# A change to a kernel

A Trainium2 kernel in raw Bass. Each change is traced through the code before it is run; then its result is given, and at the end why.

## The inputs

From the reference program:

~~~python
kernel_name = 'mk_adaln_d1_jaxref_r8_ac5a52'
~~~

The reference program's inputs, by name, type and shape:

~~~text
L0_attn_x: float32 [4, 1024, 128]
L0_attn_omega: float32 [64, 64]
L0_attn_wq: float32 [1024, 128]
L0_attn_wk: float32 [1024, 128]
L0_attn_wv: float32 [1024, 128]
L0_attn_wo: float32 [128, 1024]
L0_attn_bo: float32 [128]
L0_ffn_wg: float32 [128, 8]
L0_ffn_w1: float32 [8, 128, 512]
L0_ffn_b1: float32 [8, 512]
L0_ffn_w2: float32 [8, 512, 128]
L0_ffn_b2: float32 [8, 128]
L0_c: float32 [4, 128]
L0_wmod: float32 [128, 768]
~~~

## The kernel

This version passes the check below. Parts that the changes do not touch are left out, as marked.

~~~python
from contextlib import ExitStack
import concourse.bass as bass
from concourse import mybir
F32 = mybir.dt.float32
F32R = mybir.dt.float32r
BF16 = mybir.dt.bfloat16
I32 = mybir.dt.int32
U32 = mybir.dt.uint32
ALU = mybir.AluOpType
ACT = mybir.ActivationFunctionType
AX = mybir.AxisListType.X
P = 128
def build(nc, x, omega, wq, wk, wv, wo, bo, wg, w1, b1, w2, b2, cond, wmod, out):
    B, S, D = x.shape
# ... lines 15 to 17 left out
    NP = H // 2
    E, _, HID = w1.shape
    KH = HID // P
    N = B * S
    NCH = N // P
    CPB = S // P
    CAP = (2 * N + E - 1) // E
    NSL = E * CAP // P
    TPE = CAP // P
    GS = 4
    NG = NSL // GS
    RW = D + 3
    BLANK = 8
    VW = DH + 1
    HALF = P // 2
# ... lines 33 to 37 left out
    with ExitStack() as ctx:
# ... lines 39 to 41 left out
        def sem(name):
            if name not in sems:
                sems[name] = ctx.enter_context(nc.semaphore(name))
            return sems[name]
# ... lines 46 to 56 left out
        ident = sb("ident", [P, P])
        causal = sb("causal", [P, P])
        within = sb("within", [P, 4, HALF])
        sa_col = sb("sa_col", [P, B + 1])
        ca_col = sb("ca_col", [P, B + 1])
# ... lines 62 to 67 left out
        b1_col = sb("b1_col", [P, E * KH])
# ... lines 69 to 77 left out
        blank = [sb(f"blank{i}", [P, BLANK, RW]) for i in range(2)]
# ... lines 79 to 82 left out
        psum = [ctx.enter_context(nc.psum_tensor(f"bank{i}", [P, 512], F32)) for i in range(8)]
# ... lines 84 to 113 left out
        def attention():
            with ExitStack() as tmp:
# ... lines 116 to 142 left out
                sgn = tsb("sgn", [P, B * D])
                mag = tsb("mag", [P, B * D])
# ... lines 145 to 160 left out
                om_blk = tsb("om_blk", [P, P])
                omT_blk = tsb("omT_blk", [P, P])
                c_nat = tsb("c_nat", [B, D])
                c_sig = tsb("c_sig", [B, D])
                c_silu = tsb("c_silu", [B, D])
                siluT = tsb("siluT", [P, B])
                silu_b = tsb("silu_b", [P, B, P])
                wmod_sb = tsb("wmod_sb", [P, 6 * D])
                b1_nat = tsb("b1_nat", [E * KH, P])
# ... lines 170 to 175 stand in the diff
                TURNS = {0: ["q0", "k0", "pq0", "pk0", "v0"], 1: ["q1", "k1", "pq1", "pk1", "v1"],
                         2: ["tk0", "tk1", "a0", "a2"], 3: ["tq0", "tq1", "a1", "late0", "a3", "late1"],
                         4: ["attT0", "o0", "o2"], 5: ["attT1", "o1", "o3"],
                         6: ["early0", "early1"], 7: ["h2T", "lg", "rank", "wo", "hT"]}
                BANK = {k: b for b, ks in TURNS.items() for k in ks}
                BEFORE = {k: ks[i - 1] for ks in TURNS.values() for i, k in enumerate(ks)}
# ... lines 182 to 185 left out
                def on_steps(eng, step):
                    for c in range(0, CPB):
                        step(c, c // CPB, c % CPB)
                    with eng.Fori(1, B - 1) as b:
# ... lines 190 to 195 left out
                def live(c, ahead=0):
                    return not isinstance(c, int) or 0 <= c + ahead < NCH
                with nc.Block(no_gpsimd_drain=True) as block:
                    @block.tensor
                    def _(pe):
                        def project(kind, c, par):
                            if kind[:-1] == "q":
                                pe.wait_ge(sem(f"v{kind[-1]}_out"), times(c + 1))
                            else:
                                pe.wait_ge(sem(BEFORE[kind] + "_out"), c + 2)
                            o = psum[BANK[kind]][:]
                            w, half = kind[:-1], int(kind[-1])
                            if isinstance(c, int) and c == -1:
                                pe.wait_ge(sem("wT_split"), SPLIT[w] + 2)
                            cols = slice(half * 512, (half + 1) * 512)
                            first = HALF if half and w in ("k", "pk", "v") else 0
                            toks = slice(first, first + P)
                            pe.matmul(o, h_hi[par][:, toks], wT_hi[w][:, cols], start=True, stop=False)
                            pe.matmul(o, h_hi[par][:, toks], wT_lo[w][:, cols], start=False, stop=False)
                            pe.matmul(o, h_lo[par][:, toks], wT_hi[w][:, cols], start=False, stop=True).then_inc(sem(kind + "_in"), 1)
                        def features_T(kind, c, par):
# ... lines 217 to 225 left out
                            for i in range(4):
                                t = half * 4 + i
                                mm = pe.transpose(psum[BANK[kind]][:, i * P:(i + 1) * P], phi[k][par][:, t * P:(t + 1) * P], ident[:])
                            mm.then_inc(sem(kind + "_in"), 1)
                        def score(g, c):
# ... lines 231 to 240 left out
                            for i in range(4):
                                for side in range(2):
                                    for z in range(2):
                                        keys, r, kind = rows_of(z, side), half_rows(z), f"a{2 * g + z}"
                                        mm = pe.matmul(psum[BANK[kind]][keys, i * HALF:(i + 1) * HALF], phiT["k"][r, 4 * g + i, keys],
                                                       phiT["q"][r, 4 * g + i, half_rows(side)], start=True, stop=True)
                                        if i == 3 and side == 1:
                                            mm.then_inc(sem(kind + "_in"), 1)
                        def out(i, z, side):
                            return psum[BANK[f"o{z}"]][half_rows(side), i * VW:(i + 1) * VW]
                        def attend_state(g, c, par, j):
# ... lines 252 to 258 left out
                            for i in range(4):
                                for side in range(1 if j == 0 else 0, 2):
                                    for z in range(2):
                                        r = half_rows(z)
                                        mm = pe.matmul(out(i, z, side), phiT["q"][r, 4 * g + i, half_rows(side)],
                                                       (mid if side else state[par])[r, 4 * g + i, :],
                                                       start=(i == 0), stop=False, skip_group_check=True)
                            mm.then_inc(sem("o_begun"), 1)
                        def attend(g, c, par, j):
# ... lines 268 to 271 left out
                            for i in range(4):
                                for side in range(2):
                                    for z in range(2):
                                        keys = rows_of(z, side)
                                        mm = pe.matmul(out(i, z, side), scores[keys, (2 * g + z) * 4 + i, :],
                                                       v_sb[par][keys, 8 * z + 4 * g + i, :],
                                                       start=(j == 0 and side == 0 and i == 0), stop=(i == 3), skip_group_check=True)
                                        if i == 3 and side == 1:
                                            mm.then_inc(sem(f"o{2 * g + z}_in"), 1)
                        def state_gain(g, c, par, j):
# ... lines 282 to 285 left out
                            for i in range(4):
                                for side in range(2 if j < CPB - 1 else 1):
                                    bank = BANK[f"late{g}" if side else f"early{g}"]
                                    for z in range(2):
                                        toks, h = rows_of(z, side), 2 * (4 * g + i) + z
                                        mm = pe.matmul(psum[bank][half_rows(z), i * VW:(i + 1) * VW],
                                                       phi["k"][par][toks, h * M:(h + 1) * M], v_sb[par][toks, 8 * z + 4 * g + i, :],
                                                       start=True, stop=True)
                            mm.then_inc(sem(f"gain{g}_in"), 1)
                        def attended_T(half, c):
# ... lines 296 to 299 left out
                            for j in range(4):
                                t = half * 4 + j
                                mm = pe.transpose(psum[BANK[kind]][:, j * P:(j + 1) * P],
                                                  att[:, 2 * t:2 * t + 2, :].rearrange("p a b -> p (a b)"), ident[:])
                            mm.then_inc(sem(kind + "_in"), 1)
# ... lines 305 to 322 stand in the diff
                            k, half = WEIGHTS[n]
                            if n >= 4:
                                pe.wait_ge(sem("wT_split"), n - 3)
                            src = w_nat[k[-1]]
                            for j in range(4):
                                t = half * 4 + j
                                o = weight_bank(n)[:, j * P:(j + 1) * P]
                                if k in "qkv":
                                    mm = pe.transpose(o, src[:, t, :], ident[:])
                                else:
                                    mm = pe.matmul(o, src[:, t, :], omT_blk[:], start=True, stop=True)
                            mm.then_inc(sem("wT_filled"), 1)
                        def closing_weights():
                            pe.wait_ge(sem("wo_loaded"), 32)
                            for half in range(2):
                                for j in range(4):
# ... lines 339 to 349 stand in the diff
                            pe.transpose(psum[7][:, 0:P], xn[n][:], ident[:])
                            pe.transpose(psum[7][:, P:P + HALF], xn[n][0:HALF, :], ident[0:HALF, 0:HALF]).then_inc(sem("hT_in"), 1)
                        def opening():
                            pe.wait_ge(sem("ident_ready"), 1)
                            for i in range(16):
                                pe.transpose(psum[7][:, 0:P], ident[:], ident[:])
                            pe.wait_ge(sem("wq_loaded"), 16)
                            weights(0)
# ... lines 358 to 363 stand in the diff
                            project("q0", -1, 0)
                            project("q1", -1, 0)
# ... lines 366 to 389 stand in the diff
                            front, back, tail = live(c, 1), live(c), live(c, -1)
                            last = live(c, -2)
                            if front:
                                pe.wait_ge(sem("h_split"), c + 2)
                                project("q0", c, nxt)
                                project("q1", c, nxt)
                            if last:
                                pe.wait_ge(sem("hT_out"), times(c + 2, NCH))
                                pe.wait_ge(sem("h2_ready"), c - 1)
# ... lines 399 to 404 stand in the diff
                            if tail:
                                attend(1, c - 1, nxt, (j - 1) % CPB)
                            if last:
                                pe.wait_ge(sem("h2T_out"), c - 1)
                                pe.matmul(psum[7][:, 0:E], h2T[:], wg_sb[:], start=True, stop=True).then_inc(sem("lg_in"), 1)
                            if front:
                                project("k0", c, nxt)
                                project("k1", c, nxt)
# ... lines 413 to 420 left out
                                pe.wait_ge(sem("hot_ready"), c - 1)
                                pe.matmul(psum[7][:, 0:2 * E], tri[:], hot[:], start=True, stop=True)
                                pe.matmul(psum[7][:, 2 * E:4 * E], ones[:], hot[:], start=True, stop=True).then_inc(sem("rank_in"), 1)
# ... lines 424 to 429 stand in the diff
                                if last:
                                    pe.wait_ge(sem("rank_out"), c - 1)
                                else:
# ... lines 433 to 435 left out
                                for t in range(NP):
                                    mm = pe.matmul(psum[7][:, 0:D], attT[:, t, :], woT[:, t, :], start=(t == 0), stop=(t == NP - 1))
                                mm.then_inc(sem("wo_in"), 1)
# ... lines 439 to 442 left out
                            if front:
                                project("pk0", c, nxt)
                                project("pk1", c, nxt)
                            if live(c, 2):
# ... lines 447 to 451 left out
                                pe.transpose(psum[7][:, 0:P], xn[par][:], ident[:])
                                pe.transpose(psum[7][:, P:P + HALF], xn[par][0:HALF, :], ident[0:HALF, 0:HALF]).then_inc(sem("hT_in"), 1)
# ... lines 454 to 464 left out
                    def _(act):
# ... lines 466 to 471 left out
                        def exps(k, c, nxt):
                            act.wait_ge(sem(f"p{k}0_out"), c + 2)
                            act.wait_ge(sem(f"p{k}1_out"), c + 2)
                            if k == "q":
                                act.wait_ge(sem("tq1_in"), times(c))
                            else:
                                act.wait_ge(sem("gain1_in"), times(c))
                            act.activation(phi[k][nxt][:], expo[k][:], ACT.Exp).then_inc(sem(f"phi_{k}_ready"), 1)
                        def shift_scale(c, b, j, par):
# ... lines 481 to 484 left out
                            act.activation(h_full[:], psum[7][:, 0:P + HALF], ACT.Identity, bias=sa_col[:, own], scale=ca_col[:, own])
                            act.wait_ge(sem("v1_in"), times(c + 1))
                            apart(act)
                            act.activation(h_hi[par][:], psum[7][:, 0:P + HALF], ACT.Identity, bias=sa_col[:, own],
                                           scale=ca_col[:, own]).then_inc(sem("hT_out"), 1)
                        def values(c, nxt):
                            for half in range(2):
                                act.wait_ge(sem(f"v{half}_in"), c + 2)
                                act.wait_ge(sem("gain1_in"), times(c))
                                act.copy(v_sb[nxt][:, half * 8:half * 8 + 8, 0:DH],
                                         psum[half][:].rearrange("p (h d) -> p h d", d=DH)).then_inc(sem(f"v{half}_out"), 1)
                        def weight_hi(n):
                            k, half = WEIGHTS[n]
                            act.wait_ge(sem("wT_filled"), n + 1)
                            act.copy(by_pairs(wT_hi[k], half), weight_bank(n)[:].rearrange("p (t z m) -> p t z m", z=2, m=M)).then_inc(sem("wT_hi_done"), 1)
# ... lines 500 to 508 stand in the diff
                            act.dma_start(wg_sb[:], wg).then_inc(sem("later_loads"), 16)
                            act.dma_start(bo_b[:], bo.rearrange("(a d) -> a d", a=1).to_broadcast([P, D])).then_inc(sem("later_loads"), 16)
                            act.wait_ge(sem("s_c"), 16)
# ... lines 512 to 540 stand in the diff
                            front, back, tail = live(c, 1), live(c), live(c, -1)
                            def features_T_out(k, half):
                                act.wait_ge(sem(f"t{k}{half}_in"), c + 1)
                                act.activation(phiT[k][:, half * 4:half * 4 + 4, :].rearrange("p a b -> p (a b)"),
                                               psum[BANK[f"t{k}{half}"]][:], ACT.Copy, scale=FEATURE_SCALE).then_inc(sem(f"t{k}{half}_out"), 1)
                            last = live(c, -2)
                            if front:
                                squares("q", c)
                            if last:
                                act.wait_ge(sem("h2T_in"), c - 1)
                                act.copy(h2T[:], psum[7][:, 0:P]).then_inc(sem("h2T_out"), 1)
                            if back:
                                features_T_out("k", 0)
                            if last:
                                act.wait_ge(sem("lg_in"), c - 1)
                                act.copy(lg_now[:], psum[7][:, 0:E]).then_inc(sem("lg_out"), 1)
                            if back:
                                features_T_out("q", 0)
                            if front:
# ... lines 560 to 584 left out
                    def _(dve):
                        def sum_squares(k, c):
                            dve.wait_ge(sem(f"{k}1_out"), c + 2)
                            dve.tensor_reduce(norm[k][:], square[k][:].rearrange("p (h d) -> p h d", d=DH), AX,
                                              ALU.add).then_inc(sem(f"norm_{k}_ready"), 1)
                        def exponent(k, half, c):
# ... lines 591 to 593 left out
                            dve.scalar_tensor_tensor(
                                out=expo[k][:].rearrange("p (t z m) -> p z t m", z=2, m=M)[:, half],
                                in0=norm[k][:, half * 8:half * 8 + 8].unsqueeze(2).to_broadcast([P, 8, M]), scalar=-0.5,
                                in1=psum[half][:].rearrange("p (h m) -> p h m", m=M), op0=ALU.mult, op1=ALU.add)\
                               .then_inc(sem(f"p{k}{half}_out"), 1)
                        def weight_lo(n):
                            k, half = WEIGHTS[n]
                            dve.wait_ge(sem("wT_hi_done"), n + 1)
                            dve.tensor_tensor(by_pairs(wT_lo[k], half), weight_bank(n)[:].rearrange("p (t z m) -> p t z m", z=2, m=M),
                                              by_pairs(wT_hi[k], half).bitcast(F32), ALU.subtract).then_inc(sem("wT_split"), 1)
                        def condition(n):
                            if n == 0:
                                dve.wait_ge(sem("c_exp"), 1)
                                dve.tensor_scalar(c_sig[:], c_sig[:], 1.0, None, ALU.add).then_inc(sem("d_chain"), 1)
                                dve.wait_ge(sem("d_chain"), 1)
                                dve.reciprocal(c_sig[:], c_sig[:]).then_inc(sem("d_chain"), 1)
# ... lines 610 to 646 stand in the diff
                            weight_lo(3)
                            sum_squares("q", -1)
                            weight_lo(4)
                            weight_lo(5)
                            weight_lo(6)
                            sum_squares("k", -1)
                            weight_lo(7)
                            exponent("q", 1, -1)
                            exponent("q", 0, -1)
                            weight_lo(8)
                            weight_lo(9)
# ... lines 658 to 665 stand in the diff
                            nxt = 1 - par
                            front, back, tail = live(c, 1), live(c), live(c, -1)
                            def mask(g):
                                dve.wait_ge(sem(f"a{g}_in"), c + 1)
                                dve.tensor_tensor(scores[:, g * 4:g * 4 + 4, :],
                                                  psum[BANK[f"a{g}"]][:, 0:4 * HALF].rearrange("p (h t) -> p h t", t=HALF),
                                                  within[:], ALU.mult).then_inc(sem(f"a{g}_out"), 1)
                            def normalise(g, c):
                                for z in range(2):
                                    o = psum[BANK[f"o{z}"]][:, 0:4 * VW].rearrange("p (h w) -> p h w", w=VW)
                                    dve.wait_ge(sem(f"o{2 * g + z}_in"), c + 1)
                                    dve.tensor_scalar(den[g][:, z, :].unsqueeze(2), o[:, :, DH:VW], 1e-6, None, ALU.add)\
# ... lines 678 to 682 left out
                                for z in range(2):
                                    o = psum[BANK[f"o{z}"]][:, 0:4 * VW].rearrange("p (h w) -> p h w", w=VW)
                                    dve.tensor_tensor(heads[:, z], o[:, :, 0:DH],
                                                      rden[g][:, z, :].unsqueeze(2).to_broadcast([P, 4, DH]), ALU.mult)\
                                       .then_inc(sem(f"o{2 * g + z}_out"), 1)
                            def state_add(g):
# ... lines 689 to 693 left out
                                if j == 0:
                                    apart(dve)
                                    dve.tensor_scalar(mid[:, pairs, :], early, FEATURE_SCALE, None, ALU.mult).then_inc(done, 1)
                                else:
                                    dve.scalar_tensor_tensor(out=mid[:, pairs, :], in0=early, scalar=FEATURE_SCALE,
                                                             in1=state[par][:, pairs, :], op0=ALU.mult, op1=ALU.add).then_inc(done, 1)
# ... lines 700 to 720 left out
                            def find_places():
                                n = c - 1
                                dve.wait_ge(sem("rank_in"), n)
                                dve.tensor_tensor(place[:], psum[7][:, 0:2 * E], taken[:], ALU.add).then_inc(sem("slot_step"), 1)
                                dve.tensor_tensor(taken[:], psum[7][:, 2 * E:4 * E], taken[:], ALU.add).then_inc(sem("rank_out"), 1)
                            def find_slots():
# ... lines 727 to 731 left out
                                dve.scalar_tensor_tensor(out=place[:], in0=over[:], scalar=float(SKIP), in1=place[:],
                                                         op0=ALU.mult, op1=ALU.add).then_inc(sem("slot_step"), 1)
                                dve.wait_ge(sem("slot_step"), 5 * n - 2)
                                dve.tensor_tensor(place[:], place[:], hot[:], ALU.mult).then_inc(sem("slot_step"), 1)
                                dve.wait_ge(sem("slot_step"), 5 * n - 1)
                                dve.tensor_reduce(slot_f[:], place[:].rearrange("p (k e) -> p k e", e=E), AX, ALU.add).then_inc(sem("slot_step"), 1)
                                dve.wait_ge(sem("slot_step"), 5 * n)
                                dve.tensor_tensor(slot[par][:], slot_f[:], sign[:], ALU.mult).then_inc(sem("slot_ready"), 1)
                            def last_norm(c):
                                n, own = c - 1, slice((B - 1) * D, B * D)
                                dve.wait_ge(sem("wo_out"), c)
                                dve.tensor_tensor(upd[1][:], upd[0][:], ga_b[:, own], ALU.mult).then_inc(sem("norm2_step"), 1)
                                dve.wait_ge(sem("norm2_step"), 3 * c - 2)
                                dve.tensor_tensor(x2_now[:], x_sb[:, n * D:c * D], upd[1][:], ALU.add).then_inc(sem("x2_ready"), 1)
# ... lines 746 to 748 left out
                                dve.tensor_scalar(xn2[:], x2_now[:], mv2[:, 0:1], rs2[:, 0:1], ALU.subtract, ALU.mult).then_inc(sem("norm2_step"), 1)
                                dve.wait_ge(sem("norm2_step"), 3 * c - 1)
                                dve.tensor_tensor(xm2[:], xn2[:], cb_b[:, own], ALU.mult).then_inc(sem("norm2_step"), 1)
# ... lines 752 to 754 left out
                                dve.tensor_tensor(h2_cur[nxt][:, 0:D], xm2[:], sb_b[:, own], ALU.add).then_inc(sem("h2_ready"), 1)
                                dve.wait_ge(sem("w1_in0"), 16)
                                dve.tensor_copy(w1_hi[0], w1_nat[0][:]).then_inc(sem("w1_hi_done"), 1)
                                dve.wait_ge(sem("w1_hi_done"), 1)
                                dve.tensor_tensor(w1_lo[0], w1_nat[0][:], w1_hi[0].bitcast(F32), ALU.subtract).then_inc(sem("w1_split"), 1)
# ... lines 760 to 769 stand in the diff
                                choose()
                            if front:
                                sum_squares("k", c)
                            if last:
                                find_places()
                            if front:
# ... lines 776 to 781 left out
                            if tail:
                                dve.wait_ge(sem("x2_ready"), times(c - 1))
                                dve.wait_ge(sem("wo_in"), c)
                                dve.tensor_tensor(upd[0][:], psum[7][:, 0:D], bo_b[:], ALU.add).then_inc(sem("wo_out"), 1)
# ... lines 786 to 788 left out
                            if tail and isinstance(c, int) and c == NCH:
                                last_norm(c)
                            elif tail:
# ... lines 792 to 810 left out
                    def _(pool):
# ... lines 812 to 815 left out
                        def opening():
                            pool.memset(om_blk[:], 0.0).then_inc(sem("om_zeroed"), 1)
                            pool.memset(ident[:], 0.0).then_inc(sem("p_chain"), 1)
# ... lines 819 to 824 left out
                            for i in range(2):
                                pool.memset(blank[i][:], 0.0).then_inc(sem("p_chain"), 1)
# ... lines 827 to 855 left out
                        def step(c, b, j):
# ... lines 857 to 859 left out
                            def find_weights():
# ... lines 861 to 872 left out
                                pool.tensor_scalar(h2_cur[par][:, D + 1:D + 3], prob[:, 0:2], both[:, 0:1], None, ALU.mult).then_inc(sem("weights_ready"), 1)
                            def scatter():
# ... lines 875 to 877 left out
                                for k in range(2):
                                    pool.indirect_dma_start(
                                        out=dispatched[:, :], in_=h2_cur[par][:], in_offset=None,
                                        out_offset=bass.IndirectOffsetOnAxis(ap=slot[par][:, k:k + 1].bitcast(U32), axis=0),
                                        bounds_check=2 * E * CAP - 1, oob_is_err=False).then_inc(sem(f"sent{par}"), 16)
# ... lines 883 to 893 left out
                            if live(c, -1):
# ... lines 895 to 899 left out
                                pool.tensor_tensor(upd[1][:], upd[0][:], ga_b[:, own], ALU.mult).then_inc(sem("norm2_step"), 1)
                                pool.wait_ge(sem("norm2_step"), 3 * c - 2)
                                apart(pool)
                                pool.tensor_tensor(x2_now[:], xs, upd[1][:], ALU.add).then_inc(sem("x2_ready"), 1)
# ... lines 904 to 914 left out
                            if live(c, -1):
                                pool.wait_ge(sem("ln2_rstd"), c)
                                apart(pool)
                                pool.tensor_scalar(xn2[:], x2_now[:], mv2[:, 0:1], rs2[:, 0:1], ALU.subtract, ALU.mult).then_inc(sem("norm2_step"), 1)
                                pool.wait_ge(sem("norm2_step"), 3 * c - 1)
                                apart(pool)
                                pool.tensor_tensor(xm2[:], xn2[:], cb_b[:, own], ALU.mult).then_inc(sem("norm2_step"), 1)
# ... lines 922 to 924 left out
                                apart(pool)
                                pool.tensor_copy(h2_cur[nxt][:, D:D + 1], token[:, bass.ds(n, 1)])
                                pool.tensor_tensor(h2_cur[nxt][:, 0:D], xm2[:], sb_b[:, own], ALU.add).then_inc(sem("h2_ready"), 1)
                            if last:
                                scatter()
                            if isinstance(c, int) and c == 1:
                                pool.wait_ge(sem("dispatched_blank"), 16 * (2 * E * CAP // (P * BLANK)))
                        opening()
                        on_steps(pool, step)
                        for par in range(2):
                            pool.wait_ge(sem(f"sent{par}"), 16 * NCH)
                    @block.sync
                    def _(sp):
                        sp.dma_start(w_nat["q"][:], wq.rearrange("(j p) d -> p j d", p=P)).then_inc(sem("wq_loaded"), 16)
                        def x_piece(i):
# ... lines 940 to 949 stand in the diff
                        sp.dma_start(b1_nat[:], b1.rearrange("e (k p) -> (e k) p", p=P)).then_inc(sem("wo_loaded"), 16)
                        for i in range(1, len(X_PIECES)):
                            x_piece(i)
                        sp.dma_start(b2_b[:], b2.rearrange("(a e) d -> a (e d)", a=1).to_broadcast([P, E * D])).then_inc(sem("later_loads"), 16)
                        sp.wait_ge(sem("blank_ready"), 1)
# ... lines 955 to 966 stand in the diff
        w1_hi = [wT_hi["q"][:, i * HID:(i + 1) * HID] for i in range(2)]
        w1_lo = [wT_lo["q"][:, i * HID:(i + 1) * HID] for i in range(2)]
        attention()
        def experts():
            with ExitStack() as tmp:
# ... lines 972 to 976 left out
                region = [[tsb(f"region{k}_{i}", [P, GS, RW]) for i in range(2)] for k in range(2)]
# ... lines 978 to 980 left out
                hidden = [tsb(f"hidden{i}", [P, KH, GW]) for i in range(2)]
# ... lines 982 to 1007 left out
                with nc.Block(no_gpsimd_drain=True) as block:
                    @block.sync
                    def _(sp):
                        def step(g, j, e):
                            par, w = j % 2, j // GPE
                            sp.wait_ge(sem("rows_ready"), times(g - 1))
# ... lines 1014 to 1018 left out
                            if j % GPE == 0 and at_least(e, 1) and exists(e + 1):
                                sp.wait_ge(sem("w1_split"), e)
                                sp.dma_start(w1_nat[1 - w][:], w1_rows[bass.ds((e + 1) * P, P), :]).then_inc(sem(f"w1_in{1 - w}"), 16)
                        on_groups(sp, step)
                        for par in range(2):
                            sp.wait_ge(sem(f"y_stored{par}"), NG // 2 * 16 * GS)
                        for i in range(NPASS):
                            sp.dma_start(y_got[0][i][:], y_v[:, 0, i * HC:(i + 1) * HC, :]).then_inc(sem(f"y_loaded{i}"), 16)
                        for i in range(NPASS):
                            sp.wait_ge(sem("out_ready"), i + 1)
                            sp.dma_start(out_v[:, i * HC:(i + 1) * HC, :], x_pass(i)).then_inc(sem("out_stored"), 16)
                        sp.wait_ge(sem("out_stored"), 16 * NPASS)
                    @block.gpsimd
                    def _(pool):
                        def scatter(g, par):
                            last = isinstance(g, int) and g == NG - 1
# ... lines 1035 to 1037 left out
                            for t in range(GS):
                                if last:
                                    pool.wait_ge(sem("y_out"), NG + t)
                                pool.indirect_dma_start(
                                    out=y_rows[:, :], out_offset=bass.IndirectOffsetOnAxis(ap=row_id[par][:, t:t + 1].bitcast(U32), axis=0),
                                    in_=y_sb[par][:, t, :], in_offset=None, bounds_check=2 * N - 1, oob_is_err=False,
                                ).then_inc(sem(f"y_stored{par}"), 16)
                        pool.wait_ge(sem("y_zeroed"), 16 * (2 * N // (P * BLANK)))
                        on_groups(pool, lambda g, j, e: scatter(g, j % 2))
                    @block.tensor
                    def _(pe):
                        def down(g, par, w):
                            pe.wait_ge(sem(f"w2_in{w}"), times(((g >> 2) + 1) * 16))
                            pe.wait_ge(sem("hid3_out"), g + 1)
                            pe.wait_ge(sem("y_out"), times(g - 1))
                            last = isinstance(g, int) and g == NG - 1
                            for t in range(GS):
# ... lines 1055 to 1057 left out
                                for k in range(KH):
                                    mm = pe.matmul(psum[bank][:, t * D:(t + 1) * D], hidden[par][:, k, t * P:(t + 1) * P],
                                                   w2_sb[w][:, k, :], start=(k == 0), stop=(k == KH - 1))
                                if last:
                                    mm.then_inc(sem("y_in"), 1)
                            if not last:
                                mm.then_inc(sem("y_in"), 1)
                        def step(g, j, e):
# ... lines 1066 to 1068 left out
                            for t in range(GS):
                                mm = pe.transpose(psum[par][:, t * P:(t + 1) * P], rows[par][:, t, 0:D], ident[:])
                            mm.then_inc(sem("rowsT_in"), 1)
# ... lines 1072 to 1088 left out
                    def _(act):
                        act.dma_start(region[1][0][:], slot_rows[:, NSL:NSL + GS, :]).then_inc(sem("region_in0"), 16)
                        def step(g, j, e):
# ... lines 1092 to 1094 left out
                            act.copy(rowsT_hi[par][:], psum[par][:]).then_inc(sem("rowsT_hi_done"), 1)
                            act.wait_ge(sem("y_in"), times(g - 1))
                            for k in range(KH):
                                act.wait_ge(sem(f"hid{k}_in"), g + 1)
                                apart(act)
                                act.activation(hidden[par][:, k, :], psum[2 + k][:], ACT.Gelu,
                                               bias=b1_col[:, bass.ds(e * KH + k, 1)]).then_inc(sem(f"hid{k}_out"), 1)
# ... lines 1102 to 1205 left out
~~~

## The check

Each version is built for the chip and then run in the instruction-level simulator with its race detector on. The run must end, and the outputs must be finite and agree with the reference within bounds. A version can fail by a data race, a semaphore race, a deadlock, NaN or inf, wrong values, a read of memory that it has not written, or a refusal by the build. The simulator fills memory that was never written with NaN and refuses most reads of bytes that still belong to an earlier tile. The race detector takes semaphore waits and drains, with what follows from them, as order. Queue order serves between TensorE's matmuls and transposes, except in the row-tile case below; on another engine it does not order a compute instruction's write after an earlier compute instruction's read, whatever the distance. It also counts as data races, when nothing orders them, two engines on one PSUM bank and 32-partition quadrant, reads included; two matmuls from different row tiles of one tiling mode into one bank and quadrant; and two Pool instructions in which different Q7 cores both read or both write the same 16 partitions, the cores being counted from each operand's start partition. A wait on an engine's compute instruction covers its earlier compute instructions. Most reads of SBUF or PSUM bytes last written under another tensor's name are refused, padding included.

## Change 1, to the kernel above

~~~diff
--- before.py
+++ after.py
@@ -170,6 +170,7 @@
                 WEIGHTS = [(k, half) for k in ("q", "pq", "k", "v", "pk") for half in range(2)]
                 SPLIT = {k: 2 * i for i, k in enumerate(("q", "pq", "k", "v", "pk"))}
                 MODS = (ga_b, sb_b, cb_b, gb_b)
+                MOD_BANK = (6, 6, 2, 3)
                 X_PIECES = ((0, 3), (3, 9), (12, 10), (22, 10))
                 def weight_bank(n):
                     return psum[2 + n % 4]
@@ -305,18 +306,21 @@
                         def small():
                             pe.wait_ge(sem("silu_ready"), 1)
                             pe.transpose(psum[7][:, 0:B], c_silu[:], ident[0:B, 0:B]).then_inc(sem("small_filled"), 1)
-                            pe.wait_ge(sem("s_om"), 32)
-                            pe.transpose(psum[6][:, 0:P], om_blk[:], ident[:]).then_inc(sem("small_filled"), 1)
                             pe.wait_ge(sem("s_wmod"), 16)
                             pe.wait_ge(sem("small_used"), 1)
                             pe.matmul(psum[7][:, 0:B], wmod_sb[:, 0:D], siluT[:], start=True, stop=True)
                             pe.matmul(psum[7][:, 64:64 + B], wmod_sb[:, D:2 * D], siluT[:], start=True, stop=True).then_inc(sem("mod_filled"), 1)
-                            pe.wait_ge(sem("small_used"), 2)
+                            pe.wait_ge(sem("s_om"), 32)
+                            pe.transpose(psum[6][:, 0:P], om_blk[:], ident[:]).then_inc(sem("small_filled"), 1)
                         def modulation(m):
-                            if m:
-                                pe.wait_ge(sem("mod_used"), m)
+                            if m == 0:
+                                pe.wait_ge(sem("small_used"), 4)
+                            elif m == 1:
+                                pe.wait_ge(sem("mod_used"), 1)
+                            else:
+                                pe.wait_ge(sem("wT_split"), 7 + m)
                             for b in range(B):
-                                mm = pe.matmul(psum[6][:, b * D:(b + 1) * D], silu_b[:, b, :],
+                                mm = pe.matmul(psum[MOD_BANK[m]][:, b * D:(b + 1) * D], silu_b[:, b, :],
                                                wmod_sb[:, (2 + m) * D:(3 + m) * D], start=True, stop=True)
                             mm.then_inc(sem("mod_filled"), 1)
                         def weights(n):
@@ -339,11 +343,10 @@
                                     t = half * 4 + j
                                     mm = pe.transpose(psum[4 + half][:, j * P:(j + 1) * P], wo_nat[:, t * P:(t + 1) * P], ident[:])
                                 mm.then_inc(sem("woT_filled"), 1)
-                            pe.wait_ge(sem("mod_used"), 4)
-                            pe.transpose(psum[6][:, 0:E * KH], b1_nat[:], ident[0:E * KH, 0:E * KH]).then_inc(sem("small_filled"), 1)
+                            pe.transpose(psum[7][:, 2 * P:2 * P + E * KH], b1_nat[:], ident[0:E * KH, 0:E * KH]).then_inc(sem("small_filled"), 1)
                         def first_T(n):
                             if n == 0:
-                                pe.wait_ge(sem("small_used"), 3)
+                                pe.wait_ge(sem("small_used"), 2)
                             else:
                                 pe.wait_ge(sem("hT_out"), n)
                             pe.wait_ge(sem("xn_ready"), n + 1)
@@ -358,6 +361,7 @@
                             weights(1)
                             small()
                             first_T(0)
+                            pe.wait_ge(sem("small_used"), 3)
                             weights(2)
                             weights(3)
                             pe.wait_ge(sem("h_split"), 1)
@@ -366,24 +370,24 @@
                             pe.wait_ge(sem("kv_loaded"), 32)
                             weights(4)
                             weights(5)
-                            modulation(0)
                             weights(6)
                             project("k0", -1, 0)
                             project("k1", -1, 0)
                             weights(7)
-                            modulation(1)
                             project("pq1", -1, 0)
                             project("pq0", -1, 0)
                             weights(8)
                             weights(9)
+                            modulation(0)
                             first_T(1)
+                            project("pk0", -1, 0)
+                            project("pk1", -1, 0)
+                            modulation(1)
+                            project("v0", -1, 0)
+                            project("v1", -1, 0)
                             modulation(2)
                             modulation(3)
-                            project("pk0", -1, 0)
-                            project("pk1", -1, 0)
                             closing_weights()
-                            project("v0", -1, 0)
-                            project("v1", -1, 0)
                         def step(c, b, j):
                             par = j % 2
                             nxt = 1 - par
@@ -399,6 +403,8 @@
                                 pe.transpose(psum[7][:, 0:P], h2_cur[par][:, 0:D], ident[:]).then_inc(sem("h2T_in"), 1)
                             if tail:
                                 attend_state(1, c - 1, nxt, (j - 1) % CPB)
+                            if isinstance(c, int) and c == 0:
+                                pe.wait_ge(sem("mod_used"), 4)
                             if back:
                                 features_T("tq0", c, par)
                                 features_T("tk0", c, par)
@@ -424,6 +430,8 @@
                             if front:
                                 project("pq1", c, nxt)
                                 project("pq0", c, nxt)
+                            if isinstance(c, int) and c == 0:
+                                pe.wait_ge(sem("woT_ready"), 2)
                             if back:
                                 score(0, c)
                             if tail:
@@ -500,9 +508,9 @@
                         def modulation_out(m):
                             act.wait_ge(sem("mod_filled"), m + 2)
                             if MODS[m] is cb_b:
-                                act.activation(MODS[m][:, 0:B * D], psum[6][:], ACT.Copy, bias=1.0).then_inc(sem("mod_used"), 1)
+                                act.activation(MODS[m][:, 0:B * D], psum[MOD_BANK[m]][:], ACT.Copy, bias=1.0).then_inc(sem("mod_used"), 1)
                             else:
-                                act.copy(MODS[m][:, 0:B * D], psum[6][:]).then_inc(sem("mod_used"), 1)
+                                act.copy(MODS[m][:, 0:B * D], psum[MOD_BANK[m]][:]).then_inc(sem("mod_used"), 1)
                         def opening():
                             act.dma_start(c_nat[:], cond).then_inc(sem("s_c"), 16)
                             act.dma_start(wmod_sb[:], wmod).then_inc(sem("s_wmod"), 16)
@@ -512,29 +520,29 @@
                             act.activation(c_sig[:], c_nat[:], ACT.Exp, scale=-1.0).then_inc(sem("c_exp"), 1)
                             weight_hi(0)
                             weight_hi(1)
-                            act.wait_ge(sem("small_used"), 3)
+                            act.wait_ge(sem("small_used"), 2)
                             shift_scale(-2, -1, CPB - 2, 0)
                             weight_hi(2)
                             weight_hi(3)
                             squares("q", -1)
                             weight_hi(4)
                             weight_hi(5)
-                            modulation_out(0)
                             weight_hi(6)
                             squares("k", -1)
                             weight_hi(7)
-                            modulation_out(1)
                             weight_hi(8)
                             weight_hi(9)
                             exps("q", -1, 0)
+                            modulation_out(0)
                             shift_scale(-1, -1, CPB - 1, 1)
+                            exps("k", -1, 0)
+                            modulation_out(1)
+                            values(-1, 0)
                             modulation_out(2)
                             modulation_out(3)
-                            exps("k", -1, 0)
                             for half in range(2):
                                 act.wait_ge(sem("woT_filled"), half + 1)
                                 act.copy(woT[:, half * 4:half * 4 + 4, :].rearrange("p j d -> p (j d)"), psum[4 + half][:]).then_inc(sem("woT_ready"), 1)
-                            values(-1, 0)
                         def step(c, b, j):
                             par = j % 2
                             nxt = 1 - par
@@ -610,37 +618,45 @@
                                 dve.wait_ge(sem("d_chain"), 2)
                                 dve.tensor_tensor(c_silu[:], c_nat[:], c_sig[:], ALU.mult).then_inc(sem("silu_ready"), 1)
                                 return
-                            dve.wait_ge(sem("small_filled"), 1)
-                            dve.tensor_copy(siluT[:], psum[7][:, 0:B]).then_inc(sem("d_chain"), 1)
-                            dve.wait_ge(sem("d_chain"), 3)
-                            dve.tensor_copy(silu_b[:], siluT[:].unsqueeze(2).to_broadcast([P, B, P])).then_inc(sem("small_used"), 1)
-                            dve.wait_ge(sem("small_filled"), 2)
-                            dve.tensor_copy(omT_blk[:], psum[6][:, 0:P]).then_inc(sem("small_used"), 1)
-                            dve.wait_ge(sem("mod_filled"), 1)
-                            dve.tensor_copy(sa_col[:, 0:B], psum[7][:, 0:B])
-                            dve.tensor_scalar(ca_col[:, 0:B], psum[7][:, 64:64 + B], 1.0, None, ALU.add).then_inc(sem("small_used"), 1)
+                            if n == 1:
+                                dve.wait_ge(sem("small_filled"), 1)
+                                dve.tensor_copy(siluT[:], psum[7][:, 0:B]).then_inc(sem("small_used"), 1)
+                            if n == 2:
+                                dve.wait_ge(sem("mod_filled"), 1)
+                                dve.tensor_copy(sa_col[:, 0:B], psum[7][:, 0:B])
+                                dve.tensor_scalar(ca_col[:, 0:B], psum[7][:, 64:64 + B], 1.0, None, ALU.add).then_inc(sem("small_used"), 1)
+                                dve.wait_ge(sem("small_filled"), 2)
+                                dve.tensor_copy(omT_blk[:], psum[6][:, 0:P]).then_inc(sem("small_used"), 1)
+                            if n == 3:
+                                dve.wait_ge(sem("small_used"), 1)
+                                dve.tensor_copy(silu_b[:], siluT[:].unsqueeze(2).to_broadcast([P, B, P])).then_inc(sem("small_used"), 1)
                         def bound_gate(m):
                             t = (ga_b, gb_b)[m]
                             g = t[:, 0:B * D]
                             dve.wait_ge(sem("mod_used"), 4)
-                            dve.tensor_scalar(sgn[:], g, 0.0, -0.5, ALU.is_ge, ALU.add).then_inc(sem("gate_step"), 1)
-                            dve.wait_ge(sem("gate_step"), 3 * m + 1)
-                            dve.scalar_tensor_tensor(out=mag[:], in0=g, scalar=4.0, in1=sgn[:], op0=ALU.mult, op1=ALU.mult).then_inc(sem("gate_step"), 1)
-                            dve.wait_ge(sem("gate_step"), 3 * m + 2)
-                            dve.scalar_tensor_tensor(out=g, in0=mag[:], scalar=0.5, in1=sgn[:], op0=ALU.max, op1=ALU.mult).then_inc(sem("gate_step"), 1)
-                            dve.wait_ge(sem("gate_step"), 3 * m + 3)
+                            if m == 0:
+                                dve.wait_ge(sem("small_filled"), 3)
+                                dve.tensor_copy(b1_col[:], psum[7][:, 2 * P:2 * P + E * KH])
+                            dve.tensor_scalar(sgn[:], g, 0.0, -0.5, ALU.is_ge, ALU.add).then_inc(sem("bound_step"), 1)
+                            dve.wait_ge(sem("bound_step"), 3 * m + 1)
+                            dve.scalar_tensor_tensor(out=mag[:], in0=g, scalar=4.0, in1=sgn[:], op0=ALU.mult, op1=ALU.mult).then_inc(sem("bound_step"), 1)
+                            dve.wait_ge(sem("bound_step"), 3 * m + 2)
+                            dve.scalar_tensor_tensor(out=g, in0=mag[:], scalar=0.5, in1=sgn[:], op0=ALU.max, op1=ALU.mult).then_inc(sem("bound_step"), 1)
+                            dve.wait_ge(sem("bound_step"), 3 * m + 3)
                         def opening():
                             dve.wait_ge(sem("ident_ready"), 2)
                             for side in range(2):
                                 r = half_rows(side)
                                 dve.tensor_copy(within[r], causal[r, r].unsqueeze(1).to_broadcast([HALF, 4, HALF]))
                             condition(0)
+                            condition(1)
+                            weight_lo(0)
+                            condition(2)
                             dve.wait_ge(sem("x_begun"), 16)
                             first_moments(dve, 0)
-                            weight_lo(0)
+                            weight_lo(1)
                             first_norm(dve, 0, 0)
-                            weight_lo(1)
-                            condition(1)
+                            condition(3)
                             first_moments(dve, 1)
                             weight_lo(2)
                             first_norm(dve, 1, 1)
@@ -658,8 +674,6 @@
                             first_moments(dve, 2)
                             exponent("k", 0, -1)
                             exponent("k", 1, -1)
-                            dve.wait_ge(sem("small_filled"), 3)
-                            dve.tensor_copy(b1_col[:], psum[6][:, 0:E * KH]).then_inc(sem("small_used"), 1)
                             first_norm(dve, 2, 0)
                         def step(c, b, j):
                             par = j % 2
@@ -760,10 +774,10 @@
                             last = live(c, -2)
                             if isinstance(c, int) and c == 0:
                                 dve.wait_ge(sem("later_loads"), 16 * 6)
+                            if front:
+                                sum_squares("q", c)
                             if isinstance(c, int) and c < 2:
                                 bound_gate(c)
-                            if front:
-                                sum_squares("q", c)
                             if tail:
                                 normalise(1, c - 1)
                             if last:
@@ -940,10 +954,10 @@
                             first, n = X_PIECES[i]
                             sp.dma_start(x_sb[:, first * D:(first + n) * D].rearrange("p (c d) -> p c d", d=D),
                                          x_v[:, first:first + n, :]).then_inc(sem("later_loads" if i else "x_begun"), 16)
-                        x_piece(0)
                         sp.wait_ge(sem("om_zeroed"), 1)
                         for i in range(2):
                             sp.dma_start(om_blk[i * M:(i + 1) * M, i * DH:(i + 1) * DH], omega).then_inc(sem("s_om"), 16)
+                        x_piece(0)
                         for k, w in (("k", wk), ("v", wv)):
                             sp.dma_start(w_nat[k][:], w.rearrange("(j p) d -> p j d", p=P)).then_inc(sem("kv_loaded"), 16)
                         sp.dma_start(wo_nat[:], wo).then_inc(sem("wo_loaded"), 16)
@@ -955,12 +969,17 @@
                         for region in range(2):
                             for i in range(E * CAP // (P * BLANK)):
                                 r0 = region * E * CAP + i * P * BLANK
+                                written = region * (E * CAP // (P * BLANK)) + i
+                                if written >= 2:
+                                    sp.wait_ge(sem("dispatched_blank"), 16 * (written - 1))
                                 sp.dma_start(dispatched[r0:r0 + P * BLANK, :].rearrange("(p r) d -> p (r d)", p=P),
                                              blank[region][:].rearrange("p r d -> p (r d)")).then_inc(sem("dispatched_blank"), 16)
                         for e in range(2):
                             sp.dma_start(w1_nat[e][:], w1_rows[e * P:(e + 1) * P, :]).then_inc(sem(f"w1_in{e}"), 16)
                             sp.dma_start(w2_sb[e][:], w2_rows[:, e * KH:(e + 1) * KH, :]).then_inc(sem(f"w2_in{e}"), 16)
                         for i in range(2 * N // (P * BLANK)):
+                            if i >= 2:
+                                sp.wait_ge(sem("y_zeroed"), 16 * (i - 1))
                             sp.dma_start(y_rows[i * P * BLANK:(i + 1) * P * BLANK, :].rearrange("(p r) d -> p (r d)", p=P),
                                          blank[0][:].rearrange("p r d -> p (r d)")[:, 0:BLANK * D]).then_inc(sem("y_zeroed"), 16)
         h2_cur = [sb(f"h2_cur{i}", [P, RW]) for i in range(2)]
~~~

### Trace

**Step 1. Hunks in order.**
- Hunk 170: `MOD_BANK = (6, 6, 2, 3)`.
- Hunk 305: `small()` moves the om transpose (bank 6) last. `modulation(m)` gets per-m waits (`small_used`, `mod_used`, `wT_split`) and banks 6, 6, 2, 3.
- Hunk 339: `closing_weights` loses `mod_used >= 4`; the b1 transpose moves from bank 6 to bank 7 columns 2P onward. `first_T(0)` waits `small_used >= 2`.
- Hunks 358 and 366: PE opening adds `small_used >= 3` and reorders modulations, pk, v and closing.
- Hunks 399 and 424: at c = 0, PE waits `mod_used >= 4`, later `woT_ready >= 2`.
- Hunks 500 and 512: ACT reads `MOD_BANK[m]`; its opening is reordered.
- Hunks 610 and 658: `condition` is split in four; `bound_gate` uses `bound_step` and copies `b1_col`; the old b1 copy goes.
- Hunk 760: `sum_squares("q", c)` moves before `bound_gate`.
- Hunk 940: `x_piece(0)` follows the omega DMAs.
- Hunk 955: throttling waits on `dispatched_blank` and `y_zeroed`.

**Step 2. `small_used` counts.** All four increments are on DVE: siluT gives 1, ca_col 2, omT_blk 3, silu_b 4. PE's second part of `small` waits 1, so siluT exists. `first_T(0)` waits 2, after sa_col and ca_col have read bank 7. `weights(2)`, the first "pq" weight and first reader of `omT_blk`, follows `pe.wait_ge(sem("small_used"), 3)`. `modulation(0)` waits 4, which covers silu_b. ACT's `shift_scale(-2)` waits 2. sa_col has no increment, but the ca_col wait covers the earlier DVE instruction. silu_b reads siluT after its own wait of 1. The counts match.

**Step 3. Can the opening deadlock?** DVE `condition(1)` needs the c_silu transpose, which follows weights(0) and weights(1); neither has an n >= 4 wait. `condition(2)` needs `mod_filled` 1, then `small_filled` 2; PE supplies both after s_wmod, `small_used` 1 and s_om 32. SP issues omega after `om_zeroed`, before x_piece(0), so no circle there. PE `first_T(0)` needs xn from `first_norm(dve, 0, 0)`, after weight_lo(1), which needs ACT `weight_hi(1)`; filled already. `modulation(0)` needs `condition(3)`, which needs only siluT. ACT `modulation_out(0)` sits before shift_scale(-1); PE's modulation(0) sits before first_T(1). PE modulation(1) needs `mod_used` 1, already passed by ACT. values(-1) needs v0 and v1, which need `pk0_out` and `pk1_out` from DVE. No cycle is visible.

**Step 4. Modulation banks.** weight_bank(8) = 2 + 0 = 2 and weight_bank(9) = 3. modulation(2) waits `wT_split` 7 + 2 = 9, so weight_lo(8) is done with bank 2, and weight_hi(8) before it. modulation(3) waits 10, covering bank 3. Bank 6 for m = 0 was last read by the omT copy at `small_used` 3, below the waited 4; m = 1 waits ACT's first read. Closed by those waits. In step c = 0, `mod_used` 4 precedes tq0 (bank 3) and tk0 (bank 2).

**Step 5. Banks 4 and 5.** Weights 6 and 7 used them last. PE has waited `wT_split` 10 in modulation(3) before the wo transposes, so those reads are over. The o writes of step 0 must follow ACT's woT copies; `woT_ready` 2 stands before `score(0, c)`. The exact position of `attend_state(0, ...)` is in left-out lines.

**Step 6. Does anything order the b1 transpose in bank 7 against ACT's reads there?** The new write is `pe.transpose(psum[7][:, 2 * P:2 * P + E * KH], b1_nat[:], ...)`, on all 128 partitions. ACT's `shift_scale(-1, -1, CPB - 1, 1)` reads `psum[7][:, 0:P + HALF]` twice, also on 128 partitions. Columns 256 onward and 0 to 191 are disjoint, but the bank and quadrants are the same. The Trainium skill's PSUM page says guarding goes by bank and quadrant, not address, and that disjoint columns still collide.

The data enters by `first_T(1)`, which raises `hT_in`; ACT reads after that, and raises `hT_out` to 2. PE's waits between first_T(1) and the b1 transpose are these, besides the `wT_split` waits of `project` (10 for pk, 8 for v), DVE increments like those of modulation(2) and (3).
- pk0 and pk1: `pq0_out`, `pq1_out` >= 1, DVE increments of exponent("q").
- modulation(1): `mod_used >= 1`, ACT's modulation_out(0), which stands before shift_scale(-1) in ACT's program and so covers nothing of it.
- v0 and v1: `pk0_out`, `pk1_out` >= 1, DVE increments of exponent("k").
- modulation(2) and (3): `wT_split` 9 and 10, DVE; weight_hi(8) and (9) are earlier on ACT than shift_scale(-1).
- closing_weights: `wo_loaded >= 32`, SP loads with no ACT wait in the printed lines.

The old `mod_used >= 4` would have covered shift_scale(-1), but it is deleted.

**Step 7. Is there an indirect chain through DVE?** DVE before exponent("k") waits on `wT_hi_done`, `k1_out` from squares("k"), and q and pk products. All the ACT instructions among these precede shift_scale(-1). Lines 591 to 593 of `exponent` are left out; a wait there on `phi_k_ready` would be trivial on the first trip, since exps("k", -1, 0) itself needs `pk0_out`. h_hi[1] and h_lo[1] are not used by project at c = -1, whose par is 0. So `hT_out` 2 has no path to PE before the b1 transpose. This is a bank conflict by order.

**Step 8. The DVE read of b1 against later bank 7 writers.** `dve.tensor_copy(b1_col[:], psum[7]...)` waits `small_filled` 3 and runs in step 0 before exponent("q"). The next bank 7 write by PE in step 0 is the xn transpose after project pk0, which waits `pq0_out` >= 2, raised after bound_gate. ACT's next shift_scale follows that transpose. That read appears closed; the exponent position at step 0 is in left-out lines. The operand is fp32 in PSUM on DVE, one PSUM input, legal.

**Step 9. bound_gate.** `bound_step` takes 3m + 1, 2, 3 for m = 0 and 1, chaining sgn, mag, g. The new name has only DVE increments. It closes.

**Step 10. Throttling waits.** At written = 2, SP waits `dispatched_blank >= 16` with two DMAs in flight on one semaphore. The DMA page says the 16 engines finish independently and completion is not FIFO, so increments of either DMA can meet that wait. `y_zeroed` has the same form at i = 2. No buffer is reused on the strength of these partial waits; `blank` is only read, and the consumers wait for full totals. It is a possible semaphore race if the detector counts mixed increments, a second suspicion.

**Step 11. Weighing.** The counts, banks 2 to 6 and the DVE splits hold. The fault with a full chain is the b1 transpose into bank 7, unordered with shift_scale(-1) on ACT, since its only ACT wait (`mod_used` 1) comes earlier. It is unordered on every schedule. The mixed waits rank second. A data race is the forecast.

Verdict before the run: it fails with a data race (chance of passing: 14 in 100).

### Result

The version failed with a semaphore race.

~~~text
SemaphoreRace: SP (I-12282) waits for semaphore $218 dispatched_blank >= 16, which can be met by SP (I-12279) (incremented it to 16) and also by SP (I-12280) (incremented it to 32): on hardware the wait may pass after either.
~~~

## Trying a fix

Step 10 found it: SP's I-12282 wants `dispatched_blank >= 16` while I-12279 and I-12280 are both open, so mixed increments suffice; `y_zeroed` repeats the slip. Waiting for whole pairs cures both. Step 6's bank 7 conflict is unreported but unordered, so `hT_out` 2 is awaited too.

~~~diff
--- before.py
+++ after.py
@@ -344,4 +344,5 @@
                                     mm = pe.transpose(psum[4 + half][:, j * P:(j + 1) * P], wo_nat[:, t * P:(t + 1) * P], ident[:])
                                 mm.then_inc(sem("woT_filled"), 1)
+                            pe.wait_ge(sem("hT_out"), 2)
                             pe.transpose(psum[7][:, 2 * P:2 * P + E * KH], b1_nat[:], ident[0:E * KH, 0:E * KH]).then_inc(sem("small_filled"), 1)
                         def first_T(n):
@@ -971,6 +972,6 @@
                                 r0 = region * E * CAP + i * P * BLANK
                                 written = region * (E * CAP // (P * BLANK)) + i
-                                if written >= 2:
-                                    sp.wait_ge(sem("dispatched_blank"), 16 * (written - 1))
+                                if written >= 2 and written % 2 == 0:
+                                    sp.wait_ge(sem("dispatched_blank"), 16 * written)
                                 sp.dma_start(dispatched[r0:r0 + P * BLANK, :].rearrange("(p r) d -> p (r d)", p=P),
                                              blank[region][:].rearrange("p r d -> p (r d)")).then_inc(sem("dispatched_blank"), 16)
@@ -979,6 +980,6 @@
                             sp.dma_start(w2_sb[e][:], w2_rows[:, e * KH:(e + 1) * KH, :]).then_inc(sem(f"w2_in{e}"), 16)
                         for i in range(2 * N // (P * BLANK)):
-                            if i >= 2:
-                                sp.wait_ge(sem("y_zeroed"), 16 * (i - 1))
+                            if i >= 2 and i % 2 == 0:
+                                sp.wait_ge(sem("y_zeroed"), 16 * i)
                             sp.dma_start(y_rows[i * P * BLANK:(i + 1) * P * BLANK, :].rearrange("(p r) d -> p (r d)", p=P),
                                          blank[0][:].rearrange("p r d -> p (r d)")[:, 0:BLANK * D]).then_inc(sem("y_zeroed"), 16)
~~~

Each SP wait now asks for every increment issued before it, and later DMAs follow the wait, so no other set can meet it; two stay in flight and the totals are unchanged. `hT_out` reaches 2 after `shift_scale(-1)`, whose input `first_T(1)` supplies earlier on PE, so no cycle shows. The left-out lines around banks 4, 5 and 7 in step 0 could still hide a race. Chance of passing: 74 in 100.

The patched version passed the check.

The run confirms that the patched version passes; it was not run on a chip. The patch cures the race: each throttling wait now needs every blanking DMA so far on its semaphore. It gives up some overlap, since the next pair starts only after both of the last have landed, where the change let one follow one. The `hT_out` wait was not tested alone, so bank 7's race is not proven.

## Why change 1 failed

The rule: when DMAs make the increments, one that a wait for at least a count did not count is safe only when it is ordered after the wait, or after the increments that the wait counted. The second DMA, I-12280, is issued before the wait and waits for nothing of the first, so its increment is ordered in neither way; the Trainium skill's DMA page adds that 16 can be a mixture of both DMAs' engine increments. Before the change only the totals were awaited, which only all of the DMAs together reach.

As far as this wait goes, results on a chip would stand, since `blank` is only read and Pool waits for the totals before its scatters; only the two-in-flight limit could fail.

On a chip. Only the checker objects to this; by the code and the pages no harm to the result on a chip follows (not run).

The trace in hindsight. Step 10 found the lines and the mechanism, then called it "a possible semaphore race if the detector counts mixed increments". Two unordered DMAs and a wait that one alone can meet suffice on every schedule, so Step 11 was wrong to rank it second, and its forecast of a data race named another kind of failure than the run reported. Step 10's remark that no buffer is reused bears on chip harm, not on the check.

Step 6's bank 7 conflict was put first. No printed PE wait covers ACT's `shift_scale(-1, -1, CPB - 1, 1)`, so it is likely a real second fault, but no run named it: the message gives only the semaphore, and the patched version closes both places at once.

To carry over. To be checked when a wait asks for part of the total of a semaphore that DMAs raise, as a throttle on DMAs does: list every increment that it does not count: unless each is ordered after the wait or after the increments that it does count, the check refuses the wait, even where no data depends on it.
